# A change to a kernel

A Trainium2 kernel in raw Bass. Each change is traced through the code before it is run; then its result is given, and at the end why.

## The inputs

The reference program's inputs, by name, type and shape:

~~~text
L0_attn_x: float32 [1, 2048, 256]
L0_attn_w_aq: float32 [4, 4, 256, 128]
L0_attn_w_ak: float32 [4, 256, 128]
L0_attn_w_av: float32 [4, 256, 128]
L0_attn_w_ao: float32 [4, 4, 128, 256]
L0_ffn_w_cls: float32 [64, 256]
L0_ffn_bias: float32 [64]
L0_ffn_w_gate_up: float32 [32, 256, 256]
L0_ffn_w_down: float32 [32, 128, 256]
~~~

## The kernel

This version passes the check below. Parts that the changes do not touch are left out, as marked.

~~~python
from contextlib import ExitStack
import numpy as np
import concourse.bass as bass
from concourse import mybir
F32 = mybir.dt.float32
F32R = mybir.dt.float32r
F16 = mybir.dt.float16
BF16 = mybir.dt.bfloat16
I16 = mybir.dt.int16
U32 = mybir.dt.uint32
ALU = mybir.AluOpType
ACT = mybir.ActivationFunctionType
AX = mybir.AxisListType.X
P = 128
T, M = 2048, 256
NT = T // P
MC = M // P
E, Z, K, CAP = 32, 32, 8, 128
EZ = E + Z
FF = 128
G, H, D = 4, 4, 128
SLOT_SUB = 8
SLOT_HI = CAP // SLOT_SUB
EG = P // SLOT_HI
NG = E // EG
HALF = NT // 2
ROWS_IN, ROWS_OUT, AHEAD = 12, 8, 10
FETCH = 4
RESIDENT = 20
COMBINED = (0, 1, 2, 4)
SCATTERED = [e for e in range(E) if e not in COMBINED]
SUMS = 3
SUM_OF = [n % SUMS for n in range(len(SCATTERED))]
PAIR = 2 * P
SUM_AT = [10 + m for m in range(NT)]
ON_ACT = tuple(range(2, NT, 4))
ROW = M + E
ROWS_DRAM = T + P
EPS_LN, EPS_W, SCALE_W = 1e-5, 1e-20, 1.5
NOT_CHOSEN = 1000.0
class Steps:
    def __init__(self, eng, sem):
        self.eng, self.sem, self.n = eng, sem, 0
    def __call__(self, ins):
        ins.then_inc(self.sem, 1)
        self.n += 1
    def done(self):
        self.eng.wait_ge(self.sem, self.n)
class Signals:
    def __init__(self, nc, ctx):
        self.nc, self.ctx, self.of = nc, ctx, {}
    def __call__(self, name):
        if name not in self.of:
            self.of[name] = self.ctx.enter_context(self.nc.semaphore(f"ffn_{name}"))
        return self.of[name]
    def numbers(self):
        nums = sorted(s.num for s in self.of.values())
        assert nums == list(range(nums[0], nums[-1] + 1))
        return range(nums[0], nums[-1] + 1)
def constants(nc, ctx, x, x_in, x_loaded):
    def sb(name, shape, dt):
        return ctx.enter_context(nc.sbuf_tensor(name, shape, dt))
# ... lines 63 to 65 left out
    c["before"] = before = sb("before", [P, P], BF16)
# ... lines 67 to 77 left out
    made = ctx.enter_context(nc.semaphore("const_made"))
    with nc.Block() as block:
        @block.sync
        def _(sp):
            for q in range(4):
                ts = slice(q * NT // 4, (q + 1) * NT // 4)
                sp.dma_start(x[:, ts, :], x_in.rearrange("(t p) m -> p t m", p=P)[:, ts, :]).then_inc(x_loaded[q], 16)
        @block.gpsimd
        def _(pool):
            step = Steps(pool, made)
            step(pool.memset(ident[:, :], 0.0))
            step(pool.memset(ident16[:, :], 0.0))
            step(pool.memset(away16[:, :], 0.0))
            step(pool.memset(before[:, :], 1.0))
            step(pool.memset(future[:, :], 0.0))
            step(pool.memset(own[:, :], 1.0))
            step(pool.memset(own16[:, :], 1.0))
            step(pool.memset(same_hi[:, :], 0.0))
            step(pool.memset(ones16[:, :], 1.0))
            step(pool.memset(zeros[:, :], 0.0))
            step(pool.iota(iota_hi[:, :, :], [[SLOT_SUB, SLOT_HI], [0, NT]], base=0, channel_multiplier=0,
                           allow_small_or_imprecise_dtypes=True))
            step(pool.iota(iota_lo[:, :, :], [[1, SLOT_SUB], [0, NT]], base=0, channel_multiplier=0,
                           allow_small_or_imprecise_dtypes=True))
            step(pool.iota(token[:, :], [[P, NT]], base=1, channel_multiplier=1,
                           allow_small_or_imprecise_dtypes=True))
            step(pool.iota(spare[:, :], [[0, 1]], base=T + 1, channel_multiplier=1,
                           allow_small_or_imprecise_dtypes=True))
            step.done()
            for t, one in ((ident, 1.0), (ident16, 1.0), (away16, -NOT_CHOSEN)):
                step(pool.affine_select(out=t[:, :], in_=t[:, :], compare_op=ALU.not_equal, fill=one,
                                        base=0, pattern=[[-1, P]], channel_multiplier=1))
            step(pool.affine_select(out=before[:, :], in_=before[:, :], compare_op=ALU.is_gt, fill=0.0,
                                    base=0, pattern=[[1, P]], channel_multiplier=-1))
            step(pool.affine_select(out=future[:, :], in_=future[:, :], compare_op=ALU.is_ge, fill=-1e30,
                                    base=0, pattern=[[-1, P]], channel_multiplier=1))
            for t in (own, own16):
                step(pool.affine_select(out=t[:, :], in_=t[:, :], compare_op=ALU.is_ge, fill=0.0,
                                        base=0, pattern=[[-SLOT_HI, EG]], channel_multiplier=1))
            step.done()
            for t in (own, own16):
                step(pool.affine_select(out=t[:, :], in_=t[:, :], compare_op=ALU.is_ge, fill=0.0,
                                        base=SLOT_HI - 1, pattern=[[SLOT_HI, EG]], channel_multiplier=-1))
            for e in range(EG):
                step(pool.affine_select(out=same_hi[:, :], in_=same_hi[:, :], compare_op=ALU.not_equal, fill=1.0,
                                        base=-SLOT_HI * e, pattern=[[-1, SLOT_HI]], channel_multiplier=1))
                step.done()
    return c
def ffn(nc, n, c, sem, x, x_loaded, w, out):
    top = ExitStack()
    def sb(name, shape, dt, ctx=top):
        return ctx.enter_context(nc.sbuf_tensor(f"{n}_{name}", shape, dt))
    row_dram = nc.dram_tensor(f"{n}_row_dram", (ROWS_DRAM, ROW), F32, kind="Internal").ap()
    acc_dram = [nc.dram_tensor(f"{n}_acc_dram{a}", (ROWS_DRAM, M), F32, kind="Internal").ap() for a in range(SUMS)]
    token_rows = row_dram[0:T, :].rearrange("(t p) m -> p t m", p=P)
    token_acc = [acc_dram[a][0:T, :].rearrange("(t p) m -> p t m", p=P) for a in range(SUMS)]
    with top:
        xt_bank = [top.enter_context(nc.psum_tensor(f"{n}_xt{i}", [P, 512], F32)) for i in range(2)]
        lg = top.enter_context(nc.psum_tensor(f"{n}_lg", [P, NT, EZ], F32))
        slot_bank = [top.enter_context(nc.psum_tensor(f"{n}_slot{i}", [P, 512], F32)) for i in range(2)]
        gu_bank = [top.enter_context(nc.psum_tensor(f"{n}_gu{i}", [P, 512], F32)) for i in range(2)]
# ... lines 139 to 142 left out
        wd = sb("wd", [P, RESIDENT, M], F32)
        rows = sb("rows", [P, ROWS_IN, ROW], F32)
        rows_t = sb("rows_t", [P, 2, MC, CAP], F32)
        gate = sb("gate", [P, 2, CAP], F32)
        act_t = sb("act_t", [P, 2, CAP], F32)
        ys = sb("ys", [P, ROWS_OUT, M], F32)
        lo16 = sb("lo16", [P, E, NT], I16)
        hi16 = sb("hi16", [P, E, NT], I16)
# ... lines 151 to 156 left out
        filler = sb("filler", [P, EG], F32)
        factor = sb("factor", [P, NT], F32)
        primed = sb("primed", [P, 1], F32)
        tok = sb("tok", [P, EG], F32)
# ... lines 161 to 176 left out
        early.close()
        yc = sb("yc", [P, len(COMBINED), 2, M], F32R)
        hot = sb("hot", [P, 2, len(COMBINED), PAIR], F32R)
        acc = sb("acc", [P, SUMS, NT, M], F32)
        w_loaded, step_v, var_ready, root_done, scale_ready = map(
            sem, ("w_loaded", "step_v", "var_ready", "root_done", "scale_ready"))
        xn_act, xn_dve, xn_stored, xt_banked, xt_copied = map(
            sem, ("xn_act", "xn_dve", "xn_stored", "xt_banked", "xt_copied"))
        cls_banked, cls_copied, logits_ready, shifted, exp_done = map(
            sem, ("cls_banked", "cls_copied", "logits_ready", "shifted", "exp_done"))
        mask_ready, rank_ready, pos_read, score_ready, score_stored, factor_ready = map(
            sem, ("mask_ready", "rank_ready", "pos_read", "score_ready", "score_stored", "factor_ready"))
        group_ready, picked_ready, spread_ready, slots_banked, slots_ready = map(
            sem, ("group_ready", "picked_ready", "spread_ready", "slots_banked", "slots_ready"))
        spare_zeroed = sem("spare_zeroed")
        acc_zeroed = sem("acc_zeroed")
        exp_primed = sem("exp_primed")
        kept_warm = sem("kept_warm")
        fetched = [sem(f"fetched{i}") for i in range(E // FETCH)]
        rt_banked, rt_copied, gu_banked, silu_done, act_ready, y_banked, y_done = map(
            sem, ("rt_banked", "rt_copied", "gu_banked", "silu_done", "act_ready", "y_banked", "y_done"))
        acc_loaded = [[sem(f"acc{a}_loaded{q}") for q in range(4)] for a in range(SUMS)]
        x_added = [sem(f"x_added{a}") for a in range(SUMS)]
        iota_made, lo_done, marked, sum_banked, sum_added = map(
            sem, ("iota_made", "lo_done", "marked", "sum_banked", "sum_added"))
        stored = sem("stored")
        gathered = [top.enter_context(nc.semaphore(f"{n}_gathered{i}")) for i in range(ROWS_IN)]
        scattered = [top.enter_context(nc.semaphore(f"{n}_scattered{i}")) for i in range(SUMS)]
        def landed(n):
            return 16 * SUM_OF[:n + 1].count(SUM_OF[n])
        def combined(e):
            return sum(c <= e for c in COMBINED)
        def xn_by_act(tiles):
            return sum(t < tiles for t in ON_ACT)
        def wait_xn(eng, tiles):
            if xn_by_act(tiles):
                eng.wait_ge(xn_act, xn_by_act(tiles))
            eng.wait_ge(xn_dve, tiles - xn_by_act(tiles))
        block = top.enter_context(nc.Block())
        @block.sync
        def _(sp):
            sp.dma_start(wcls_raw[:, :], w["cls"]).then_inc(w_loaded, 16)
            sp.dma_start(bias[:, :], w["bias"].rearrange("(a n) -> a n", a=1).to_broadcast([P, EZ])).then_inc(w_loaded, 16)
            sp.dma_start(row_dram[T:T + P, :], c["zeros"][:, :]).then_inc(spare_zeroed, 16)
            def fetch(i):
                es = slice(i * FETCH, (i + 1) * FETCH)
                to = slice(i * FETCH % RESIDENT, i * FETCH % RESIDENT + FETCH)
                if i * FETCH >= RESIDENT:
                    sp.wait_ge(y_banked, (i + 1) * FETCH - RESIDENT)
                sp.dma_start(wgu[:, to].rearrange("p e c f -> p (e c) f"),
                             w["gate_up"][es].rearrange("e (c p) f -> p (e c) f", p=P)).then_inc(fetched[i], 16)
                sp.dma_start(wd[:, to], w["down"][es].rearrange("e p m -> p e m")).then_inc(fetched[i], 16)
            fetch(0)
            for a in range(SUMS):
                sp.dma_start(acc_dram[a].rearrange("(p t) m -> p t m", p=P),
                             c["zeros"][:, 0:M].unsqueeze(1).to_broadcast([P, ROWS_DRAM // P, M])).then_inc(acc_zeroed, 16)
            for q in range(4):
                ts = slice(q * NT // 4, (q + 1) * NT // 4)
                wait_xn(sp, (q + 1) * NT // 4)
                sp.dma_start(token_rows[:, ts, 0:M], xn[:, ts, :]).then_inc(xn_stored, 16)
            fetch(1)
            for h in range(2):
                hs = slice(h * HALF, (h + 1) * HALF)
                sp.wait_ge(score_ready, h + 1)
                sp.dma_start(token_rows[:, hs, M:ROW], score[:, hs, 0:E]).then_inc(score_stored, 16)
            for i in range(2, E // FETCH):
                sp.wait_ge(gu_banked, (i - 2) * FETCH + 1)
                fetch(i)
            sp.wait_ge(factor_ready, 1)
            for a in range(SUMS):
                sp.wait_ge(scattered[a], 16 * SUM_OF.count(a))
                for q in range(4):
                    ts = slice(q * NT // 4, (q + 1) * NT // 4)
                    sp.dma_start(acc[:, a, ts, :], token_acc[a][:, ts, :]).then_inc(acc_loaded[a][q], 16)
            if out is not None:
                for q in range(4):
                    ts = slice(q * NT // 4, (q + 1) * NT // 4)
                    sp.wait_ge(x_added[SUMS - 1], q + 1)
                    sp.dma_start(out.rearrange("(t p) m -> p t m", p=P)[:, ts, :], x[:, ts, :]).then_inc(stored, 16)
                sp.wait_ge(stored, 4 * 16)
        @block.gpsimd
        def _(pool):
            def gather(e):
                if e >= ROWS_IN:
                    pool.wait_ge(y_done, e - ROWS_IN + 1)
                    if e - ROWS_IN in COMBINED:
                        pool.wait_ge(lo_done, combined(e - ROWS_IN))
                if e % EG == 0:
                    pool.wait_ge(slots_ready, e // EG + 1)
                pool.indirect_dma_start(
                    out=rows[:, e % ROWS_IN, :], out_offset=None, in_=row_dram,
                    in_offset=bass.IndirectOffsetOnAxis(tok_index[:, e:e + 1], 0)).then_inc(gathered[e % ROWS_IN], 16)
            def scatter(n):
                e, a = SCATTERED[n], SUM_OF[n]
                pool.wait_ge(y_done, e + 1)
                if a in SUM_OF[:n]:
                    pool.wait_ge(scattered[a], landed(n) - 16)
                pool.indirect_dma_start(
                    out=acc_dram[a], out_offset=bass.IndirectOffsetOnAxis(tok_index[:, e:e + 1], 0),
                    in_=ys[:, n % ROWS_OUT, :], in_offset=None, compute_op=ALU.add).then_inc(scattered[a], 16)
            pool.iota(iota_t[:, :], [[1, T]], base=0, channel_multiplier=0,
                      allow_small_or_imprecise_dtypes=True).then_inc(iota_made, 1)
            pool.wait_ge(spare_zeroed, 16)
            pool.wait_ge(xn_stored, 64)
            pool.wait_ge(score_stored, 32)
            for e in range(AHEAD):
                gather(e)
            pool.wait_ge(acc_zeroed, 16 * SUMS)
            for e in range(E):
                if e + AHEAD < E:
                    gather(e + AHEAD)
                if e in SCATTERED:
                    scatter(SCATTERED.index(e))
        @block.scalar
        def _(act):
            def normalize(t):
                nc.scalar.activation(xn[:, t, :], x[:, t, :], ACT.Identity, bias=small[:, 8, t:t + 1],
                                     scale=small[:, 2, t:t + 1]).then_inc(xn_act, 1)
            def evict(q):
                act.wait_ge(xt_banked, q + 1)
                nc.scalar.activation(
                    xn_t[:, :, q * 2 * P:(q + 1) * 2 * P].rearrange("p c (t j) -> p t c j", t=2),
                    xt_bank[q % 2][:, :].rearrange("p (t c j) -> p t c j", t=2, c=MC), ACT.Copy).then_inc(xt_copied, 1)
            def exponent(h):
                hs = slice(h * HALF, (h + 1) * HALF)
                act.wait_ge(shifted, h + 1)
                nc.scalar.activation(score[:, hs, :], biased[:, hs, :], ACT.Exp).then_inc(exp_done, 1)
            act.wait_ge(var_ready, 1)
            nc.scalar.activation(small[:, 1, :], small[:, 0, :], ACT.Sqrt).then_inc(root_done, 1)
            nc.scalar.activation(primed[:, :], c["spare"][:, :], ACT.Exp, scale=0.0).then_inc(exp_primed, 1)
            act.wait_ge(cls_banked, 1)
            nc.scalar.activation(wcls_t[:, :, :], lg[:, 0:MC, :], ACT.Copy).then_inc(cls_copied, 1)
            act.wait_ge(scale_ready, 1)
            normalize(ON_ACT[0])
            normalize(ON_ACT[1])
            for q in range(NT // 2):
                evict(q)
                if q < 2:
                    normalize(ON_ACT[q + 2])
                if q == 5:
                    exponent(0)
            exponent(1)
            def silu(e):
                act.wait_ge(gu_banked, e + 1)
                if e >= 2:
                    act.wait_ge(act_ready, e - 1)
                nc.scalar.activation(gate[:, e % 2, :], gu_bank[e % 2][:, 0:CAP], ACT.Silu).then_inc(silu_done, 1)
            def weigh(e):
                act.wait_ge(y_banked, e + 1)
                weight = rows[:, e % ROWS_IN, M + e:M + e + 1]
                if e in COMBINED:
                    nc.scalar.activation(yc[:, COMBINED.index(e), 0, :], y_bank[e % 2], ACT.Copy, scale=weight).then_inc(y_done, 1)
                else:
                    n = SCATTERED.index(e)
                    if n >= ROWS_OUT:
                        act.wait_ge(scattered[SUM_OF[n - ROWS_OUT]], landed(n - ROWS_OUT))
                    nc.scalar.activation(ys[:, n % ROWS_OUT, :], y_bank[e % 2], ACT.Copy, scale=weight).then_inc(y_done, 1)
            for e in range(E + 1):
                if e < E:
                    silu(e)
                if e > 0:
                    weigh(e - 1)
        @block.tensor
        def _(pe):
            def keep_warm(n):
                for _ in range(n):
                    ins = pe.matmul(gu_bank[0][:, :], c["ident16"][:, :],
                                    c["ones16"][:, :].unsqueeze(1).to_broadcast([P, 512 // P, P]), start=True, stop=True)
                ins.then_inc(kept_warm, 1)
            keep_warm(30 if x_loaded is not None else 42)
            pe.wait_ge(w_loaded, 32)
            for ch in range(MC):
                ins = pe.transpose(lg[:, ch, :], wcls_raw[:, ch * P:(ch + 1) * P], c["ident"][0:EZ, 0:EZ])
            ins.then_inc(cls_banked, 1)
            def logits(q):
                pe.wait_ge(xt_copied, q + 1)
                for t in range(2 * q, 2 * q + 2):
                    for ch in range(MC):
                        ins = pe.matmul(lg[:, t, :], xn_t[:, ch, t * P:(t + 1) * P], wcls_t[:, ch, :],
                                        start=ch == 0, stop=ch == MC - 1)
                if q % (HALF // 2) == HALF // 2 - 1:
                    ins.then_inc(logits_ready, 1)
# ... lines 359 to 372 left out
            for h in range(2):
                ts = slice(h * HALF, (h + 1) * HALF)
                keep_warm((12, 26)[h])
                pe.wait_ge(mask_ready, h + 1)
                pe.matmul(rank[:, ts, :], c["before"][:, :], mask16[:, ts, 0:E], start=h == 0, stop=False,
                          skip_group_check=True)
                ins = pe.matmul(rank[:, ts, :], c["away16"][:, :], mask16[:, ts, 0:E], start=False, stop=False,
                                skip_group_check=True)
                for t in range(h * HALF, min((h + 1) * HALF, NT - 1)):
# ... lines 382 to 385 left out
            def pick(g):
                pe.wait_ge(group_ready, g + 1)
                if g == 1:
                    pe.wait_ge(pos_read, 1)
                if g >= 2:
                    pe.wait_ge(slots_ready, g - 1)
                for t in range(NT):
                    ins = pe.matmul(slot_bank[(g + 1) % 2][:, 0:EG * SLOT_SUB],
                                    hot_hi[:, g % 2, :, :, t].rearrange("p e a -> p (e a)"),
                                    vals[:, g % 2, :, :, t].rearrange("p e b -> p (e b)"),
                                    start=t == 0, stop=t == NT - 1)
                ins.then_inc(picked_ready, 1)
            def place(g):
                pe.wait_ge(spread_ready, g + 1)
                pe.matmul(slot_bank[(g + 1) % 2][:, 256:256 + EG], spread[:, :, :].rearrange("p a b -> p (a b)"),
                          c["own16"][:, :], start=True, stop=True).then_inc(slots_banked, 1)
            def turn(e):
                pe.wait_ge(gathered[e % ROWS_IN], 16 * (e // ROWS_IN + 1))
                if e >= 2:
                    pe.wait_ge(rt_copied, e - 1)
                for ch in range(MC):
                    ins = pe.transpose(xt_bank[e % 2][:, ch * P:(ch + 1) * P], rows[:, e % ROWS_IN, ch * P:(ch + 1) * P],
                                       c["ident"][:, :])
                ins.then_inc(rt_banked, 1)
            def gate_up(e):
                if e % FETCH == 0:
                    pe.wait_ge(fetched[e // FETCH], 32)
                pe.wait_ge(rt_copied, e + 1)
                if e >= 2:
                    pe.wait_ge(act_ready, e - 1)
                for half in range(2):
                    for ch in range(MC):
                        ins = pe.matmul(gu_bank[e % 2][:, half * CAP:(half + 1) * CAP],
                                        wgu[:, e % RESIDENT, ch, half * FF:(half + 1) * FF], rows_t[:, e % 2, ch, :],
                                        start=ch == 0, stop=ch == MC - 1)
                ins.then_inc(gu_banked, 1)
            def down(e):
                pe.wait_ge(act_ready, e + 1)
                if e >= 2:
                    pe.wait_ge(y_done, e - 1)
                    if e - 2 in COMBINED:
                        pe.wait_ge(lo_done, combined(e - 2))
                pe.matmul(y_bank[e % 2], act_t[:, e % 2, :], wd[:, e % RESIDENT, :], start=True, stop=True).then_inc(y_banked, 1)
            def sum_tile(m):
                if m == 0:
                    pe.wait_ge(slots_ready, NG)
                    pe.wait_ge(y_done, COMBINED[-1] + 1)
                    pe.wait_ge(lo_done, len(COMBINED))
                pe.wait_ge(marked, m // 2 + 1)
                if m >= 2:
# ... lines 436 to 463 left out
        def _(dve):
# ... lines 465 to 475 left out
            v.done()
            dve.tensor_scalar(var, mv[:, :, 1], EPS_LN, None, ALU.add).then_inc(var_ready, 1)
            dve.wait_ge(root_done, 1)
            v(dve.reciprocal(inv, root))
# ... lines 480 to 487 left out
            v.done()
            dve.scalar_tensor_tensor(small[:, 8, :], mv[:, :, 0], -1.0, inv, ALU.mult, ALU.mult).then_inc(scale_ready, 1)
            for t in range(NT):
                if t not in ON_ACT:
                    dve.tensor_scalar(xn[:, t, :], x[:, t, :], mv[:, t, 0:1], inv[:, t:t + 1],
                                      ALU.subtract, ALU.mult).then_inc(xn_dve, 1)
            big, den, chosen, zero_w = (small[:, i, :] for i in range(4, 8))
            def over(a, width):
                return a.unsqueeze(2).to_broadcast([P, a.shape[1], width])
            def choose(h):
# ... lines 498 to 506 left out
                v.done()
                dve.tensor_tensor(score[:, hs, :], score[:, hs, :], over(den[:, hs], EZ), ALU.mult).then_inc(score_ready, 1)
                dve.wait_ge(score_ready, h + 1)
                v(dve.tensor_tensor(biased[:, hs, :], score[:, hs, :],
# ... lines 511 to 522 left out
            def weight_factor():
# ... lines 524 to 529 left out
                v.done()
                v(dve.tensor_scalar(chosen, chosen, EPS_W, None, ALU.add))
                v.done()
                v(dve.reciprocal(chosen, chosen))
                v.done()
                v(dve.tensor_scalar(chosen, chosen, SCALE_W, None, ALU.mult))
                v.done()
                v(dve.tensor_tensor(zero_w, zero_w, chosen, ALU.mult))
                v.done()
                v(dve.scalar_tensor_tensor(zero_w, zero_w, 1.0, chosen, ALU.add, ALU.mult))
                v.done()
                dve.tensor_scalar(factor[:, :], zero_w, 0.5, None, ALU.mult).then_inc(factor_ready, 1)
            dve.wait_ge(rank_ready, 1)
            dve.tensor_scalar(pos16[:, :, :], rank.rearrange("p t e -> p e t"), NOT_CHOSEN, None, ALU.add).then_inc(pos_read, 1)
            dve.wait_ge(pos_read, 1)
            v(dve.tensor_scalar(lo16[:, :, :], pos16[:, :, :], SLOT_SUB - 1, None, ALU.bitwise_and))
            v.done()
            v(dve.tensor_tensor(hi16[:, :, :], pos16[:, :, :], lo16[:, :, :], ALU.subtract))
            v.done()
            def mark_hi(g):
                es = slice(g * EG, (g + 1) * EG)
                if g >= 2:
                    dve.wait_ge(picked_ready, g - 1)
                v(dve.tensor_tensor(hot_hi[:, g % 2],
                                    hi16[:, es, :].unsqueeze(2).to_broadcast([P, EG, SLOT_HI, NT]),
                                    c["iota_hi"][:, :, :].unsqueeze(1).to_broadcast([P, EG, SLOT_HI, NT]), ALU.is_equal))
            def mark_lo(g):
                es = slice(g * EG, (g + 1) * EG)
                v(dve.tensor_tensor(hot_lo[:, :, :, :],
                                    lo16[:, es, :].unsqueeze(2).to_broadcast([P, EG, SLOT_SUB, NT]),
                                    c["iota_lo"][:, :, :].unsqueeze(1).to_broadcast([P, EG, SLOT_SUB, NT]), ALU.is_equal))
                v.done()
                dve.tensor_tensor(vals[:, g % 2], hot_lo[:, :, :, :],
                                  c["token"][:, :].unsqueeze(1).unsqueeze(1).to_broadcast([P, EG, SLOT_SUB, NT]),
                                  ALU.mult).then_inc(group_ready, 1)
                dve.wait_ge(group_ready, g + 1)
            def spread_out(g):
                dve.wait_ge(picked_ready, g + 1)
                v(dve.tensor_tensor(picked[:, :, :], slot_bank[(g + 1) % 2][:, 0:EG * SLOT_SUB].rearrange("p (e b) -> p b e", e=EG),
                                    c["own"][:, :].unsqueeze(1).to_broadcast([P, SLOT_SUB, EG]), ALU.mult))
                v.done()
                v(dve.tensor_reduce(summed[:, :], picked[:, :, :], AX, ALU.add))
                v.done()
                dve.tensor_tensor(spread[:, :, :], summed[:, :].unsqueeze(1).to_broadcast([P, SLOT_HI, SLOT_SUB]),
                                  c["same_hi"][:, :].unsqueeze(2).to_broadcast([P, SLOT_HI, SLOT_SUB]),
                                  ALU.mult).then_inc(spread_ready, 1)
            def index(g):
                dve.wait_ge(slots_banked, g + 1)
                got = slot_bank[(g + 1) % 2][:, 256:256 + EG]
                v(dve.tensor_scalar(filler[:, :], got, 0.0, c["spare"][:, :], ALU.is_equal, ALU.mult))
                v.done()
                if g == 0:
                    v(dve.tensor_scalar(tok[:, :], got, -1.0, None, ALU.add))
                dve.scalar_tensor_tensor(tok_index[:, g * EG:(g + 1) * EG], got, -1.0, filler[:, :],
                                         ALU.add, ALU.add).then_inc(slots_ready, 1)
            dve.wait_ge(iota_made, 1)
            mark_hi(0)
            mark_lo(0)
            mark_hi(1)
            spread_out(0)
            index(0)
            mark_lo(1)
            spread_out(1)
            index(1)
            def copy_rows(e):
                dve.wait_ge(rt_banked, e + 1)
                if e >= 2:
                    dve.wait_ge(gu_banked, e - 1)
                dve.tensor_copy(rows_t[:, e % 2], xt_bank[e % 2][:, 0:M].rearrange("p (c s) -> p c s", c=MC)).then_inc(rt_copied, 1)
            def gated(e):
                dve.wait_ge(silu_done, e + 1)
                if e >= 2:
                    dve.wait_ge(y_banked, e - 1)
                dve.tensor_tensor(act_t[:, e % 2, :], gate[:, e % 2, :], gu_bank[e % 2][:, CAP:2 * CAP],
                                  ALU.mult).then_inc(act_ready, 1)
            def lower(e):
                k = COMBINED.index(e)
                dve.wait_ge(y_done, e + 1)
                dve.scalar_tensor_tensor(yc[:, k, 1, :], y_bank[e % 2], rows[:, e % ROWS_IN, M + e:M + e + 1],
                                         yc[:, k, 0, :].bitcast(F32), ALU.mult, ALU.subtract).then_inc(lo_done, 1)
            def mark_tokens(p, ks):
                if ks[0] == 0 and p >= 2:
                    dve.wait_ge(sum_banked, 2 * (p - 1))
                for k in ks:
                    ins = dve.tensor_scalar(hot[:, p % 2, k, :], iota_t[:, p * PAIR:(p + 1) * PAIR],
                                            tok[:, COMBINED[k]:COMBINED[k] + 1], None, ALU.is_equal)
                if ks[-1] == len(COMBINED) - 1:
                    ins.then_inc(marked, 1)
            def add_sum(m):
                dve.wait_ge(sum_banked, m + 1)
                dve.scalar_tensor_tensor(x[:, m, :], slot_bank[m % 2][:, 0:M], factor[:, m:m + 1], x[:, m, :],
                                         ALU.mult, ALU.add).then_inc(sum_added, 1)
            copy_rows(0)
            for e in range(E):
                if e + 1 < E:
                    copy_rows(e + 1)
                gated(e)
                if e - 1 in COMBINED:
                    lower(e - 1)
                if e == FACTOR_AT:
                    weight_factor()
                for m in range(NT):
                    if m % 2 == 0 and e == SUM_AT[m] - 2:
                        mark_tokens(m // 2, range(0, 2))
                    if m % 2 == 0 and e == SUM_AT[m] - 1:
                        mark_tokens(m // 2, range(2, 4))
                    if e == SUM_AT[m] + 1:
                        add_sum(m)
                for g in range(2, NG):
                    if e == PICK_AT[g] - 2:
                        mark_hi(g)
                    if e == PICK_AT[g] - 1:
                        mark_lo(g)
                    if e == PLACE_AT[g] - 1:
                        spread_out(g)
                    if e == PLACE_AT[g]:
                        index(g)
            dve.wait_ge(factor_ready, 1)
            for a in range(SUMS):
                for q in range(4):
                    dve.wait_ge(acc_loaded[a][q], 16)
                    for t in range(q * NT // 4, (q + 1) * NT // 4):
                        ins = dve.scalar_tensor_tensor(x[:, t, :], acc[:, a, t, :], factor[:, t:t + 1], x[:, t, :],
                                                       ALU.mult, ALU.add)
                    ins.then_inc(x_added[a], 1)
                if a + 1 < SUMS:
                    dve.wait_ge(x_added[a], 4)
PICK_AT = {2: 2, 3: 6}
PLACE_AT = {2: 4, 3: 8}
FACTOR_AT = 9
NB = 4
BW = NB * P
BLOCKS = T // BW
CHUNKS = NB * BLOCKS * (BLOCKS + 1) // 2
ITEMS = CHUNKS
ADDS = 2 * BLOCKS
SLOTS = 3
ROWS = NB * BLOCKS
STATS = 8
def chunk_cols(a, ch):
    i, edges = a // NB, [c * BW for c in range(a // NB + 1)] + [(a + 1) * P]
    if a % NB == 0 and i:
        edges[i] -= P
    return edges[ch], edges[ch + 1]
def chunk_no(a, ch):
    return sum(r // NB + 1 for r in range(a)) + ch
def item_no(i, j):
    return NB * i * (i + 1) // 2 + j
PE_ORDER = {
# ... lines 679 to 696 left out
DVE_ORDER = {
# ... lines 698 to 711 left out
ACT_ORDER = {
# ... lines 713 to 726 left out
POOL_ORDER = {
# ... lines 728 to 733 left out
def steps_of(text):
    plan = []
    for word in text.split():
        nxt = int(word.endswith("+"))
        word = word.rstrip("+")
        if word[0] == "W":
            plan.append(("W" + word[1], (), nxt) if word[1] in "OQ" else ("WKV", (word[1],), nxt))
        elif word[0] in "XY" and word[1] != "V":
            plan.append((word[0], (word[1], int(word[2:])), nxt))
# ... lines 743 to 746 left out
def bank_uses(plan):
    return [s[:2] for s in plan if s[0] in ("T", "R")]
def attention(nc, c, ffn_signals, x, w, cos_dram, sin_dram):
    top = ExitStack()
    def sb(name, shape, dt, ctx=top):
        return ctx.enter_context(nc.sbuf_tensor(f"at_{name}", shape, dt))
    def sem(name):
        return top.enter_context(nc.semaphore(f"at_{name}"))
# ... lines 755 to 757 left out
    with top:
        s_bank = [top.enter_context(nc.psum_tensor(f"at_s{i}", [P, BW], F32)) for i in range(BLOCKS)]
        t_bank = [top.enter_context(nc.psum_tensor(f"at_t{i}", [P, BW], F32)) for i in range(SLOTS)]
        o_bank = top.enter_context(nc.psum_tensor("at_o", [P, BW], F32))
# ... lines 762 to 805 left out
        XG = BLOCKS * (1 + H)
        def walk(eng, order, steps):
            body, tails = steps_of(order["body"]), {kind: steps_of(order[kind]) for kind in ("next", "edge", "last")}
            steps(steps_of(order["open"]), "open", 0, 0, 0)
            with eng.Fori(0, G - 1) as g:
                with eng.Fori(0, H - 1) as h:
                    steps(body + tails["next"], "next", g * H + h, g, h)
                steps(body + tails["edge"], "edge", g * H + H - 1, g, H - 1)
            with eng.Fori(0, H - 1) as h:
                steps(body + tails["next"], "next", (G - 1) * H + h, G - 1, h)
            steps(body + tails["last"], "last", G * H - 1, G - 1, H - 1)
# ... lines 817 to 820 left out
        def score_bank(a, ch):
            return s_bank[chunk_no(a, ch) % BLOCKS]
        def bank_of(kind, step):
            return uses[kind].index(step) % SLOTS
        def wait_bank(eng, kind, step, hh):
            n = uses[kind].index(step) - SLOTS
            before, back = (uses[kind][n], 0) if n >= 0 else (last[n], 1)
            if before[0] == "T":
                eng.wait_ge(t_lo, (hh - back) * ITEMS + item_no(*before[1]) + 2)
            else:
                eng.wait_ge(r_added, (hh - back) * ADDS + 2 * before[1][0] + before[1][1] + 3)
        def chunk_at(kind, what, ch, g, h, nxt):
            if kind == "open":
                return 2 * ch + (what == "Q")
            if kind == "edge" and nxt:
                g, h = g + 1, 0
            elif nxt:
                h = h + 1
            return g * XG + ch if what == "K" else g * XG + BLOCKS + h * BLOCKS + ch
        spare_bank = t_bank + [o_bank]
        first_bank = s_bank + spare_bank
        def turn_slot(kind, which):
            return chunk_at(kind, which[0], which[1], 0, 0, 0) % 2
        def x_bank(kind, which):
            return first_bank[chunk_at(kind, which[0], which[1], 0, 0, 0)] if kind == "open" else s_bank[which[1]]
        def v_bank(kind, ch):
            return spare_bank[ch] if kind == "open" else s_bank[ch]
        def v_turned(kind):
            return vt_open if kind == "open" else vt
        block = top.enter_context(nc.Block())
        @block.sync
        def _(sp):
            def load_kv(which, g):
                sp.dma_start(wkv_raw[:, :, :], w[which][g].rearrange("(c p) d -> p c d", p=P)).then_inc(wkv_loaded, 16)
            def load_q(hh):
                sp.dma_start(wq_raw[:, :, :], w["q"].rearrange("g h (c p) d -> (g h) p c d", p=P)[hh]).then_inc(wq_loaded, 16)
            def load_o(hh):
                sp.dma_start(wo_raw[:, :], w["o"].rearrange("g h d m -> (g h) d m")[hh]).then_inc(wo_loaded, 16)
            load_kv("k", 0)
            load_q(0)
            sp.dma_start(wv_raw, w["v"][0].rearrange("(c p) d -> p c d", p=P)).then_inc(wv_loaded, 16)
            for ch in range(BLOCKS):
                cs = slice(ch * BW, (ch + 1) * BW)
                sp.dma_start(cos[:, cs], cos_dram[:, cs]).then_inc(tables_loaded[ch], 16)
                sp.dma_start(sin[:, cs], sin_dram[:, cs]).then_inc(tables_loaded[ch], 16)
            load_o(0)
            sp.sem_clear(ffn_signals)
            def load_next(hh):
                sp.wait_ge(wq_split, hh + 1)
                load_q(hh + 1)
                sp.wait_ge(wo_split, hh + 1)
                load_o(hh + 1)
            with sp.Fori(0, G - 1) as g:
                with sp.Fori(0, H) as h:
                    load_next(g * H + h)
                sp.wait_ge(wkv_split, 2 * g + 2)
                load_kv("k", g + 1)
                sp.wait_ge(wkv_split, 2 * g + 3)
                load_kv("v", g + 1)
            with sp.Fori(0, H - 1) as h:
                load_next((G - 1) * H + h)
        @block.gpsimd
        def _(pool):
            def split(parts, raw, done, count):
                pool.tensor_copy(parts[:, 0], raw).then_inc(split_hi, 1)
                pool.wait_ge(split_hi, count)
                pool.tensor_tensor(parts[:, 1], raw, parts[:, 0].bitcast(F32), ALU.subtract).then_inc(done, 1)
            def steps(plan, kind, hh, g, h):
                for what, which, nxt in plan:
                    if what == "WKV":
                        if which[0] == "V":
                            pool.wait_ge(wv_loaded, 16)
                            split(wv_open, wv_raw, wkv_split, 3)
                        else:
                            pool.wait_ge(wkv_loaded, 16)
                            split(wkv, wkv_raw[:, :, :], wkv_split, 1)
                    elif what == "WQ":
                        pool.wait_ge(wq_loaded, 16)
                        split(wq, wq_raw[:, :, :], wq_split, 2)
                    elif what == "X":
                        n = chunk_at(kind, which[0], which[1], g, h, nxt)
                        r = turn_slot(kind, which)
                        cs = slice(which[1] * BW, (which[1] + 1) * BW)
                        if kind == "open" and which[0] == "K":
                            pool.wait_ge(tables_loaded[which[1]], 32)
                        pool.wait_ge(x_swapped, 2 * (n + 1))
                        pool.tensor_tensor(swapped[:, r, :], swapped[:, r, :], sin[:, cs], ALU.mult).then_inc(x_sin, 1)
                        pool.wait_ge(x_sin, n + 1)
                        pool.wait_ge(x_cos, n + 1)
                        pool.tensor_tensor(turned[:, r, :], turned[:, r, :], swapped[:, r, :], ALU.add).then_inc(x_turned, 1)
            walk(pool, POOL_ORDER, steps)
        @block.scalar
        def _(act):
            act.wait_ge(var_ready, 1)
            nc.scalar.activation(small[:, 1, :], small[:, 0, :], ACT.Sqrt).then_inc(root_done, 1)
            nc.scalar.activation(primed[:, :], c["spare"][:, :], ACT.Exp, scale=0.0).then_inc(exp_primed, 1)
            act.wait_ge(scale_ready, 1)
            def steps(plan, kind, hh, g, h):
                for what, which, nxt in plan:
                    if what == "C":
                        t, = which
                        nc.scalar.activation(xn[:, t, :], x[:, t, :], ACT.Identity, bias=small[:, 4, t:t + 1],
                                             scale=small[:, 2, t:t + 1]).then_inc(xn_act, 1)
                    elif what == "D":
                        q, = which
                        act.wait_ge(xt_banked, q + 1)
                        nc.scalar.activation(xt[:, 0, :, q * 2 * P:(q + 1) * 2 * P].rearrange("p c (t j) -> p t c j", t=2),
                                             first_bank[q][:, :].rearrange("p (t c j) -> p t c j", t=2, c=MC),
                                             ACT.Copy).then_inc(xt_hi, 1)
                    elif what == "X":
                        n = chunk_at(kind, which[0], which[1], g, h, nxt)
                        r = turn_slot(kind, which)
                        act.wait_ge(x_banked, n + 1)
                        act.wait_ge(x_hi, n + 1)
                        for half in range(2):
                            nc.scalar.activation(swapped[half * 64:half * 64 + 64, r, :],
                                                 x_bank(kind, which)[64 - half * 64:128 - half * 64, :],
                                                 ACT.Copy).then_inc(x_swapped, 1)
                    elif what == "Y":
                        n = chunk_at(kind, which[0], which[1], g, h, nxt)
                        dst = kt if which[0] == "K" else qt
                        act.wait_ge(x_turned, n + 1)
                        nc.scalar.activation(dst[:, 0, which[1] * BW:(which[1] + 1) * BW], turned[:, turn_slot(kind, which), :],
                                             ACT.Copy).then_inc(x_hi, 1)
                    elif what == "U":
                        ch, = which
                        act.wait_ge(u_banked, (g + nxt) * BLOCKS + ch + 1)
                        nc.scalar.activation(v_turned(kind)[:, ch * BW:(ch + 1) * BW], v_bank(kind, ch)[:, :], ACT.Copy).then_inc(u_copied, 1)
                    elif what == "XV":
                        ch, = which
                        gg = g + nxt
                        act.wait_ge(v_banked, gg * BLOCKS + ch + 1)
                        nc.scalar.activation(vv[:, 0, ch * NB:(ch + 1) * NB, :],
                                             v_bank(kind, ch)[:, :].rearrange("p (t d) -> p t d", t=NB), ACT.Copy).then_inc(v_hi, 1)
                    elif what == "E":
                        a, ch = which
                        k0, k1 = chunk_cols(a, ch)
                        act.wait_ge(max_ready, (hh + nxt) * ROWS + a + 1)
                        nc.scalar.activation(prob[(a // NB) % 2][:, a % NB, k0:k1],
                                             score_bank(a, ch)[:, 0:k1 - k0], ACT.Exp, bias=neg_max[:, a % STATS:a % STATS + 1],
                                             accum_out=row_sum[:, a % STATS, ch:ch + 1]).then_inc(exp_done, 1)
                    elif what == "T":
                        i, j = which
                        c0 = max(j - NB * i, 0) * P
                        act.wait_ge(t_banked, hh * ITEMS + item_no(i, j) + 1)
                        nc.scalar.activation(pt[:, item_no(i, j) % SLOTS, 0, c0:], t_bank[bank_of(kind, (what, which))][:, c0:],
                                             ACT.Copy).then_inc(t_hi, 1)
                    elif what == "O":
                        act.wait_ge(pv_done, hh * ITEMS + item_no(which[0], NB * (which[0] + 1) - 1) + 1)
                        nc.scalar.activation(ot[:, 0, :], o_bank[:, :], ACT.Copy).then_inc(o_hi, 1)
            walk(act, ACT_ORDER, steps)
        @block.tensor
        def _(pe):
# ... lines 974 to 977 left out
            PAIRS = ((0, 0), (0, 1), (1, 0))
# ... lines 979 to 1095 left out
        def _(dve):
# ... lines 1097 to 1109 left out
            var, root, inv, tmp = (small[:, i, :] for i in range(4))
            dve.tensor_scalar(var, mv[:, :, 1], EPS_LN, None, ALU.add).then_inc(var_ready, 1)
            dve.wait_ge(root_done, 1)
            v(dve.reciprocal(inv, root))
# ... lines 1114 to 1121 left out
            v.done()
            dve.scalar_tensor_tensor(small[:, 4, :], mv[:, :, 0], -1.0, inv, ALU.mult, ALU.mult).then_inc(scale_ready, 1)
            def split(parts, raw, done, count):
                dve.tensor_copy(parts[:, 0], raw).then_inc(split_hi, 1)
                dve.wait_ge(split_hi, count)
                dve.tensor_tensor(parts[:, 1], raw, parts[:, 0].bitcast(F32), ALU.subtract).then_inc(done, 1)
            def steps(plan, kind, hh, g, h):
                for what, which, nxt in plan:
                    if what == "C":
                        t, = which
                        dve.tensor_scalar(xn[:, t, :], x[:, t, :], mv[:, t, 0:1], inv[:, t:t + 1],
                                          ALU.subtract, ALU.mult).then_inc(xn_dve, 1)
                    elif what == "D":
                        q, = which
# ... lines 1136 to 1163 left out
                    elif what == "X":
# ... lines 1165 to 1170 left out
                        dve.wait_ge(x_swapped, 2 * (n + 1))
                        dve.tensor_tensor(turned[:, r, :], x_bank(kind, which)[:, :], cos[:, cs], ALU.mult).then_inc(x_cos, 1)
                    elif what == "Y":
                        n = chunk_at(kind, which[0], which[1], g, h, nxt)
# ... lines 1175 to 1184 left out
                    elif what == "S":
# ... lines 1186 to 1192 left out
                        ins = dve.tensor_reduce(out, score_bank(a, ch)[:, 0:width], AX, ALU.max, negate=n == 1)
                        ins.then_inc(max_part if n > 1 else max_ready, 1)
                        if n > 1 and ch == n - 1:
                            dve.wait_ge(max_part, (hh + nxt) * (CHUNKS - NB) + chunk_no(a, 0) - NB + n)
                            dve.tensor_reduce(neg_max[:, st:st + 1], row_max[:, st, 0:n], AX, ALU.max, negate=True)\
                               .then_inc(max_ready, 1)
                    elif what == "N":
# ... lines 1200 to 1204 left out
                        if n > 1:
                            dve.tensor_reduce(block_sum[:, :], row_sum[:, at, 0:n], AX, ALU.add).then_inc(sum_part, 1)
                            dve.wait_ge(sum_part, (hh + nxt) * (BLOCKS - 1) + i)
                        dve.reciprocal(inv_sum[:, NB * i:NB * i + NB],
                                       block_sum[:, :] if n > 1 else row_sum[:, at, 0]).then_inc(inv_ready, 1)
                    elif what == "T":
                        i, j = which
# ... lines 1212 to 1231 left out
def program(nc, x_in, w_aq, w_ak, w_av, w_ao, w_cls, bias, w_gate_up, w_down, cos, sin, out):
    with ExitStack() as ctx:
        x = ctx.enter_context(nc.sbuf_tensor("x", [P, NT, M], F32))
        x_loaded = [ctx.enter_context(nc.semaphore(f"x_loaded{q}")) for q in range(4)]
        c = constants(nc, ctx, x, x_in[0], x_loaded)
        wf = {"cls": w_cls, "bias": bias, "gate_up": w_gate_up, "down": w_down}
        wa = {"q": w_aq, "k": w_ak, "v": w_av, "o": w_ao}
        signals = Signals(nc, ctx)
        ffn(nc, "ffn1", c, signals, x, x_loaded, wf, None)
        attention(nc, c, signals.numbers(), x, wa, cos, sin)
        ffn(nc, "ffn2", c, signals, x, None, wf, out[0])
_INS = ["L0_attn_x", "L0_attn_w_aq", "L0_attn_w_ak", "L0_attn_w_av", "L0_attn_w_ao",
        "L0_ffn_w_cls", "L0_ffn_bias", "L0_ffn_w_gate_up", "L0_ffn_w_down"]
_OUTS = [((1, T, M), "float32")]
def rotation_tables():
    half = D // 2
    freqs = np.power(np.float32(10000.0), -np.arange(half, dtype=np.float32) / np.float32(half)).astype(np.float32)
    angles = (np.arange(T, dtype=np.float32)[:, None] * freqs[None, :]).astype(np.float64)
    scale = D ** -0.25
    cos, sin = np.cos(angles).T * scale, np.sin(angles).T * scale
    return (np.ascontiguousarray(np.concatenate([cos, cos]).astype(np.float32)),
            np.ascontiguousarray(np.concatenate([-sin, sin]).astype(np.float32)))
def kernel(**inputs):
# ... lines 1255 to 1262 left out
    for name, a in laid.items():
        a = _np.ascontiguousarray(a)
        arrays[f"in_{name}_dram"] = a
        args.append(nc.dram_tensor(f"in_{name}_dram", a.shape, _mybir.dt.from_np(a.dtype), kind="ExternalInput").ap())
    for i, (shape, dtype) in enumerate(_OUTS):
        dt = _mybir.dt.from_np(_np.dtype(dtype))
        args.append(nc.dram_tensor(f"out_{i}_dram", shape, dt, kind="ExternalOutput").ap())
# ... lines 1270 to 1273 left out
~~~

## The check

Each version is built for the chip and then run in the instruction-level simulator with its race detector on. The run must end, and the outputs must be finite and agree with the reference within bounds. A version can fail by a data race, a semaphore race, a deadlock, NaN or inf, wrong values, a read of memory that it has not written, or a refusal by the build. The simulator fills memory that was never written with NaN and refuses most reads of bytes that still belong to an earlier tile.

## Change 1, to the kernel above

~~~diff
--- before.py
+++ after.py
@@ -24,13 +24,16 @@
 EG = P // SLOT_HI
 NG = E // EG
 HALF = NT // 2
-ROWS_IN, ROWS_OUT, AHEAD = 12, 8, 10
+ROWS_IN, ROWS_OUT = 12, 8
 FETCH = 4
 RESIDENT = 20
 COMBINED = (0, 1, 2, 4)
 SCATTERED = [e for e in range(E) if e not in COMBINED]
 SUMS = 3
-SUM_OF = [n % SUMS for n in range(len(SCATTERED))]
+EARLY_END = 15
+SUM_OF = [n % SUMS if n < EARLY_END else 1 + n % 2 for n in range(len(SCATTERED))]
+EARLY_ADD = [24 + q for q in range(NT // 2)]
+GATHERED_AT = [ROWS_IN + 2 + (n * 2 + 1) // 3 for n in range(len(SCATTERED))]
 PAIR = 2 * P
 SUM_AT = [10 + m for m in range(NT)]
 ON_ACT = tuple(range(2, NT, 4))
@@ -195,7 +198,8 @@
         fetched = [sem(f"fetched{i}") for i in range(E // FETCH)]
         rt_banked, rt_copied, gu_banked, silu_done, act_ready, y_banked, y_done = map(
             sem, ("rt_banked", "rt_copied", "gu_banked", "silu_done", "act_ready", "y_banked", "y_done"))
-        acc_loaded = [[sem(f"acc{a}_loaded{q}") for q in range(4)] for a in range(SUMS)]
+        early_loaded = [sem(f"early_loaded{q}") for q in range(NT // 2)]
+        acc_loaded = [None] + [[sem(f"acc{a}_loaded{q}") for q in range(4)] for a in range(1, SUMS)]
         x_added = [sem(f"x_added{a}") for a in range(SUMS)]
         iota_made, lo_done, marked, sum_banked, sum_added = map(
             sem, ("iota_made", "lo_done", "marked", "sum_banked", "sum_added"))
@@ -243,7 +247,12 @@
                 sp.wait_ge(gu_banked, (i - 2) * FETCH + 1)
                 fetch(i)
             sp.wait_ge(factor_ready, 1)
-            for a in range(SUMS):
+            sp.wait_ge(scattered[0], 16 * SUM_OF.count(0))
+            for q in range(NT // 2):
+                ts = slice(2 * q, 2 * q + 2)
+                sp.wait_ge(gu_banked, EARLY_ADD[q] - 2)
+                sp.dma_start(acc[:, 0, ts, :], token_acc[0][:, ts, :]).then_inc(early_loaded[q], 16)
+            for a in range(1, SUMS):
                 sp.wait_ge(scattered[a], 16 * SUM_OF.count(a))
                 for q in range(4):
                     ts = slice(q * NT // 4, (q + 1) * NT // 4)
@@ -279,14 +288,13 @@
             pool.wait_ge(spare_zeroed, 16)
             pool.wait_ge(xn_stored, 64)
             pool.wait_ge(score_stored, 32)
-            for e in range(AHEAD):
+            for e in range(GATHERED_AT[0]):
                 gather(e)
             pool.wait_ge(acc_zeroed, 16 * SUMS)
-            for e in range(E):
-                if e + AHEAD < E:
-                    gather(e + AHEAD)
-                if e in SCATTERED:
-                    scatter(SCATTERED.index(e))
+            for n in range(len(SCATTERED)):
+                if n and GATHERED_AT[n] > GATHERED_AT[n - 1] and GATHERED_AT[n] <= E:
+                    gather(GATHERED_AT[n] - 1)
+                scatter(n)
         @block.scalar
         def _(act):
             def normalize(t):
@@ -619,11 +627,19 @@
                 dve.wait_ge(sum_banked, m + 1)
                 dve.scalar_tensor_tensor(x[:, m, :], slot_bank[m % 2][:, 0:M], factor[:, m:m + 1], x[:, m, :],
                                          ALU.mult, ALU.add).then_inc(sum_added, 1)
+            def add_early(q):
+                dve.wait_ge(early_loaded[q], 16)
+                for t in range(2 * q, 2 * q + 2):
+                    ins = dve.scalar_tensor_tensor(x[:, t, :], acc[:, 0, t, :], factor[:, t:t + 1], x[:, t, :],
+                                                   ALU.mult, ALU.add)
+                ins.then_inc(x_added[0], 1)
             copy_rows(0)
             for e in range(E):
                 if e + 1 < E:
                     copy_rows(e + 1)
                 gated(e)
+                if e in EARLY_ADD:
+                    add_early(EARLY_ADD.index(e))
                 if e - 1 in COMBINED:
                     lower(e - 1)
                 if e == FACTOR_AT:
@@ -644,8 +660,8 @@
                         spread_out(g)
                     if e == PLACE_AT[g]:
                         index(g)
-            dve.wait_ge(factor_ready, 1)
-            for a in range(SUMS):
+            dve.wait_ge(x_added[0], NT // 2)
+            for a in range(1, SUMS):
                 for q in range(4):
                     dve.wait_ge(acc_loaded[a][q], 16)
                     for t in range(q * NT // 4, (q + 1) * NT // 4):
~~~

### Trace

1. The diff, hunk by hunk.
 - Constants: `AHEAD` goes. `SUM_OF` becomes n % 3 below 15 and 1 + n % 2 from 15 on. `EARLY_ADD` is 24..31 and `GATHERED_AT` has 28 entries.
 - Semaphores: 8 `early_loaded`, and `acc_loaded` only for sums 1 and 2 (16 where there were 12).
 - `sync`: sum 0 is read back in 8 pieces of two tiles, each behind a `gu_banked` wait. Sums 1 and 2 stay as four pieces each.
 - `gpsimd`: the order of `gather` and `scatter` is rewritten, touching `rows`, `ys`, `gathered` and `scattered`.
 - `vector`: `add_early(q)` at e = 24..31 touches `x`, `acc[:, 0]` and `x_added[0]`. The closing loop covers sums 1 and 2 after `x_added[0]` reaches 8.

2. Tables. `SCATTERED` is 3, 5, 6, ..., 31, so index 0 is expert 3 and index n ≥ 1 is expert n + 4, with 28 entries. Sum 0 takes n = 0, 3, 6, 9, 12, which is 5 scatters and a final value of 80; the last belongs to expert 16. At the switch, n = 14 and n = 15 both go to sum 2. `scatter(15)` waits `landed(15) - 16`, which is `landed(14)`. The accumulates into one DRAM tensor therefore stay in series, as the Trainium skill's DMA page requires of accumulating DMAs on the same bytes.

3. Is a `ys` slot reused too soon under the new `SUM_OF`? `weigh` for n = 23 waits `scattered[SUM_OF[15]]`, sum 2, for `landed(15)`. Sum 2 has n = 2, 5, 8, 11, 14, 15 by then, giving 96. Since each scatter into a sum waits for the one before, 96 can only mean that n = 15 has landed. No fault there.

4. Are all gathers issued exactly once? `GATHERED_AT[n]` = 14 + (2n + 1) // 3 gives 14, 15, 15, 16, 17, 17, 18, 19, 19, ... The opening loop does rows 0..13. Then n = 1 gathers 14, n = 3 gathers 15, n = 4 gathers 16. At the end: n = 24 gives 49 // 3 = 16, so 30; n = 25 gives 51 // 3 = 17, so 31; n = 26 gives 53 // 3 = 17, so 31; n = 27 gives 55 // 3 = 18, so 32. Gathers 29, 30 and 31 therefore come at n = 24, 25 and 27. Rows 0..31 are each gathered once.

5. Do the opening gathers 12 and 13 reuse `rows` slots 0 and 1 safely, and can they be reached? `gather(12)` waits `y_done` 1 and `lo_done` 1, and `gather(13)` waits 2 and 2. The transpose, `weigh` and `lower` of the old row all precede those values. Reaching them needs experts 0 and 1, whose rows are gathered first. `weigh` waits for a scatter only from n = 8, expert 12. `gather(8)` needs `slots_ready` 2, which `index(1)` gives before the DVE expert loop. The opening gets through.

6. Does each `scatter(n)` wait on something whose row has already been gathered? It waits `pool.wait_ge(y_done, e + 1)`. `weigh(e)` on ACT comes in loop trip e + 1, after `silu(e + 1)`. That call waits `gu_banked` e + 2, hence `gate_up(e + 1)`, hence `rt_copied` and `turn(e + 1)`, hence the gather of row e + 1. DVE asks the same: `copy_rows(e + 1)` is issued before `gated(e)`. So row e + 1 (n + 5 for n ≥ 1) must be gathered before the wait of `scatter(n)`, except for e = 31.
 - n = 0: e = 3 needs row 4; rows to 13 are issued.
 - n = 12: e = 16 needs row 17; `GATHERED_AT` is 22, so rows to 21 are issued.
 - n = 23: e = 27 needs row 28; `GATHERED_AT` is 29, so row 28 is issued.
 - n = 24: e = 28 needs row 29, issued.
 - n = 25: e = 29 needs row 30, issued just before.
 - n = 26: e = 30 needs row 31; the last issued is row 30.

7. Following n = 26. The condition `GATHERED_AT[n] > GATHERED_AT[n - 1]` is 31 > 31, false, so no gather is issued. `scatter(26)` puts `wait_ge(y_done, 31)` on the Pool queue. `gather(31)` stands behind it, in trip n = 27.
 - `y_done` reaches 31 only through `weigh(30)`, as one increment is made per expert.
 - ACT has `silu(31)` before it, which waits `gu_banked` 32. That is the last increment, made by `gate_up(31)`.
 - `gate_up(31)` waits `rt_copied` 32, from `copy_rows(31)`, which waits `rt_banked` 32, from `turn(31)`.
 - `turn(31)` waits `gathered[31 % 12]`, i.e. slot 7, for 16 * (31 // 12 + 1) = 48. Slot 7 receives 16 from each of gathers 7, 19 and 31, so it stands at 32.
 - `gather(31)` cannot issue until Pool passes its wait.
 The circle is closed on printed lines alone. The omitted PE loop can only reorder `turn` and `gate_up`; it cannot supply gather 31.

8. Could any other increment free it? `y_done` is incremented only in `weigh`, and `gathered` only in `gather`. In the old order `gather(31)` came at e = 21, ten experts ahead, so this dependence never bound.

9. Early sum 0. SP waits `scattered[0]` ≥ 80, with `scatter(12)` being expert 16, and then `gu_banked` 22..29. `add_early(q)` runs at e = 24 + q and waits `early_loaded[q]` 16. No circle arises: of `gu_banked`, piece 0 needs only gate_up of expert 21. Expert fetches are all queued before these waits. SP ends up behind the blocked scatters only for sums 1 and 2.

10. Order on `x`: `add_sum(m)` runs at e = 11 + m, so tiles 14 and 15 are written at e = 25 and 26, while `add_early(7)` is at e = 31. Tiles 0 and 1 are written at e = 11 and 12, before e = 24. Other DVE instructions with cross-engine waits lie between. `x_added[0]` gets 8 increments, matching `NT // 2`. `acc[:, 0, ts, :]` is 2 x 256 floats per partition on both sides, and the operands are fp32 SBUF, legal for VectorE.

11. Forecast. The value paths, reuse waits and early addition hold. The new gather schedule is one row short at n = 26: Pool waits for expert 30's output, ACT and DVE hold that output behind expert 31's row, and that row's gather is queued behind the Pool wait. This is met on every schedule, already in the first ffn, so a hang is expected.

Verdict before the run: it deadlocks (chance of passing: 3 in 100).

### Result

The version deadlocked.

~~~text
DeadlockException: Deadlock detected!
simulate(): machine quiescent with 5 timeline(s) still parked — deadlock:
  Core 0: PL waits for ACT, ACT waits for PE, PE waits for PL.
  The program has branches, so an instruction said to be still to come may never run.
  Core 0: PL is stuck at I-446 (EventSemaphore, just before kernel.py:283): ffn_y_done (Sem149) is 27 and must be >= 28. ACT I-670 (Activation, kernel.py:341) would add 1, but comes 1 instruction after I-669, where ACT is stuck; 36 more instructions would add to it.
  Core 0: ACT is stuck at I-669 (EventSemaphore, just before kernel.py:341): ffn_y_banked (Sem148) is 27 and must be >= 28. PE I-1511 (Matmult, kernel.py:436) would add 1, but comes 4 instructions after I-1506, where PE is stuck; 36 more instructions would add to it.
  Core 0: PE is stuck at I-1506 (EventSemaphore, just before kernel.py:415): ffn1_gathered5 (Sem180) is 32 and must be >= 48. PL I-453 (DMACopy, kernel.py:275) would add 16, but comes 4 instructions after I-446, where PL is stuck.
  Core 0: SP is stuck at I-205 (DMACopy, kernel.py:259): ffn1_scattered1 (Sem188) is 144 and must be >= 176. PL I-458 (DMACopy, kernel.py:283) would add 16, but comes 7 instructions after I-446, where PL is stuck; 1 more instruction would add to it.
  Core 0: DVE is stuck at I-2030 (EventSemaphore, just before kernel.py:606): ffn_rt_banked (Sem143) is 29 and must be >= 30. PE I-1508 (Matmult, kernel.py:415) would add 1, but comes 2 instructions after I-1506, where PE is stuck; 34 more instructions would add to it.
~~~

## Trying a fix

Pool waits `y_done` >= 28, the wait of `scatter(23)` for expert 27, and `y_done` is 27. ACT lacks `y_banked` 28. PE's `y_banked` matmul comes 4 instructions after its stop, a wait for `gathered5` >= 48. Slot 5 holds rows 5, 17 and 29, so PE stands in `turn(29)` before `down(27)`. Step 6 asked only for row e + 1; row e + 2 is needed. `GATHERED_AT[23]` is 14 + 47 // 3 = 29, rows to 28, and `gather(29)` stands behind Pool's wait. The line `GATHERED_AT = ...` set this off. Before `scatter(n)` it must supply at least min(e + 3, E) rows. Entries 24, 25 and 26 are short by one as well, step 7's case included. A floor there mends all four and leaves earlier gathers alone.

~~~diff
--- before.py
+++ after.py
@@ -34,5 +34,5 @@
 SUM_OF = [n % SUMS if n < EARLY_END else 1 + n % 2 for n in range(len(SCATTERED))]
 EARLY_ADD = [24 + q for q in range(NT // 2)]
-GATHERED_AT = [ROWS_IN + 2 + (n * 2 + 1) // 3 for n in range(len(SCATTERED))]
+GATHERED_AT = [max(ROWS_IN + 2 + (n * 2 + 1) // 3, min(e + 3, E)) for n, e in enumerate(SCATTERED)]
 PAIR = 2 * P
 SUM_AT = [10 + m for m in range(NT)]
~~~

Entries 22 to 27 become 29, 30, 31, 32, 32, 32, so gathers 29, 30 and 31 come at n = 23, 24 and 25, each once. Their slot waits, `y_done` 18 to 20, are already met, since `scatter(22)` waited for 27. The early pieces had all been issued, as SP stood at `scattered1`. What remains is a race hidden in the unreached tail, such as the last additions to `x`; the printed waits order those, so a pass is likely. Chance of passing: 88 in 100.

The patched version passed the check.

The run confirms that the floor of min(e + 3, E) rows, which reaches row e + 2, ends the hang, and that the early addition of sum 0 runs through; the version was not run on a chip. It cures the fault: gathers 29, 30 and 31 move to n = 23, 24 and 25, each before the wait that needs it. It gives up only the 2/3 pace at entries 23 to 26. Entries 24 to 26 were not tested apart from 23.

## Why change 1 failed

The rule comes from the code and the message: a wait cannot be met by an increment that depends on work queued behind it on the same in-order queue. Before the change, `gather(e + AHEAD)` stood ten rows in front of the scatter of expert e until no row was left, past the two rows by which PE turns ahead. A chip would hang too: the Trainium skill's page on debugging hangs names unsatisfiable semaphore waits as a cause (not run).

The trace in hindsight. The forecast was right, but the place was three scatters late. Step 7 decided it: its circle at n = 26 follows from printed lines, yet Pool already stops at n = 23 and never reaches it.

Step 6 is false in taking row e + 1 as enough at "n = 23: e = 27 needs row 28" (it also needs row 29, not issued), "n = 24: e = 28 needs row 29" (row 30) and "n = 25: e = 29 needs row 30" (row 31). It used the DVE and ACT distance of one, where PE turns two ahead, an order set in the left-out loop and shown by the message for row 29; for rows 30 and 31 it is inferred. Its lines for n = 0 and n = 12 ask too little in the same way, but rows 5 and 18 are issued there. Step 11 is false at "This is met on every schedule", said of n = 26: n = 23 comes first.

The patched version lacks the n = 26 fault too, as `gather(31)` is issued at n = 25. Its pass also bears out steps 9 and 10 in the simulator.

To carry over. When a fixed prefetch distance on an in-order queue becomes a schedule table, check at every entry up to the last that each row the consuming engine takes before producing the awaited result is issued before the wait.
